# Token stage: routing weights, row copies and shared-expert gating interleaved on ScalarE and VectorE, with merge and the next chunk's low split reordered

A Trainium2 kernel in raw Bass, reviewed for correctness before it was run.

## The reference

~~~python
import numpy as np
import jax
import jax.numpy as jnp
def _softmax(x, axis=-1):
    return jax.nn.softmax(x, axis=axis)
def _gelu(x):
    return jax.nn.gelu(x, approximate=True)
def _silu(x):
    return jax.nn.silu(x)
def _sigmoid(x):
    return jax.nn.sigmoid(x)
def _layernorm(x, axis=-1, eps=1e-05):
    m = jnp.mean(x, axis=axis, keepdims=True)
    v = jnp.var(x, axis=axis, keepdims=True)
    return (x - m) / jnp.sqrt(v + eps)
def _scatter_add(tgt, idx, src, axis=0):
    return tgt.at[idx].add(src)
def _segment_sum(src, seg, n):
    return jax.ops.segment_sum(src, seg, n)
kernel_name = 'mk_adaln_d1_jaxref_r4_9f3fa3'
def setup_inputs(seed: int=0):
    np.random.seed(seed)
    _w = jnp.asarray
    def _L0_attn_setup():
        import jax, jax.numpy as jnp
        import numpy as np
        DIM = 256
        HID = 1024
        NUM_HEADS = 4
        WINDOW = 128
        NUM_PM = 64
        NEG = -1e+30
        def _swa(x_in, wq, wk, wv, wo):
            B, S, D = x_in.shape
            h, dh = (NUM_HEADS, D // NUM_HEADS)
            q = (x_in @ wq.T).reshape(B, S, h, dh).transpose(0, 2, 1, 3)
            k = (x_in @ wk.T).reshape(B, S, h, dh).transpose(0, 2, 1, 3)
            v = (x_in @ wv.T).reshape(B, S, h, dh).transpose(0, 2, 1, 3)
            i = jnp.arange(S)[:, None]
            j = jnp.arange(S)[None, :]
            mask = (j <= i) & (j > i - WINDOW)
            logits = jnp.einsum('bhqd,bhkd->bhqk', q, k) / np.sqrt(dh).astype(np.float32)
            logits = jnp.where(mask, logits, NEG)
            attn = jax.nn.softmax(logits, axis=-1)
            out = jnp.einsum('bhqk,bhkd->bhqd', attn, v)
            out = out.transpose(0, 2, 1, 3).reshape(B, S, D)
            return out @ wo.T
        def _mlp(w1, b1, w2, b2, x):
            return jax.nn.silu(x @ w1.T + b1) @ w2.T + b2
        key = jax.random.key(seed)
        ks = jax.random.split(key, 12)
        B, S = (2, 512)
        sc = 0.02
        n = lambda k, shape, s=sc: jax.random.normal(k, shape, jnp.float32) * s
        return {'x': n(ks[0], (B, S, DIM), 1.0), 'mem': n(ks[1], (NUM_PM, DIM), 1.0), 'wq': n(ks[2], (DIM, DIM)), 'wk': n(ks[3], (DIM, DIM)), 'wv': n(ks[4], (DIM, DIM)), 'wo': n(ks[5], (DIM, DIM)), 'w1': n(ks[6], (HID, DIM)), 'b1': jnp.zeros((HID,), jnp.float32), 'w2': n(ks[7], (DIM, HID)), 'b2': jnp.zeros((DIM,), jnp.float32), 'lin1': n(ks[8], (DIM, DIM)), 'lin2': n(ks[9], (DIM, DIM)), 'alpha': jnp.float32(0.0001), 'theta': jnp.float32(0.0001)}
    _L0_attn_in = _L0_attn_setup()
    def _L0_ffn_setup():
        import jax, jax.numpy as jnp
        import numpy as np
        TOPK = 8
        NUM_EXPERTS = 64
        FFN = 768
        CAPACITY = 160
        def _swiglu(x, w1, w2):
            h = x @ w1.T
            x1, x2 = jnp.split(h, 2, axis=-1)
            return x1 * jax.nn.silu(x2) @ w2.T
        key = jax.random.key(seed)
        ks = jax.random.split(key, 6)
        B, S, H = (1, 128, 256)
        scale = 0.02
        return {'hidden_states': jax.random.normal(ks[0], (B, S, H), jnp.float32), 'wg': jax.random.normal(ks[1], (NUM_EXPERTS, H), jnp.float32) * scale, 'shared_w1': jax.random.normal(ks[2], (2 * FFN, H), jnp.float32) * scale, 'shared_w2': jax.random.normal(ks[3], (H, FFN), jnp.float32) * scale, 'expert_w1': jax.random.normal(ks[4], (NUM_EXPERTS, 2 * FFN, H), jnp.float32) * scale, 'expert_w2': jax.random.normal(ks[5], (NUM_EXPERTS, H, FFN), jnp.float32) * scale}
    _L0_ffn_in = _L0_ffn_setup()
    _L0_c = _w((lambda *s: np.random.randn(*s).astype(np.float32) * 0.05)(1, 256))
    _L0_wmod = _w((lambda *s: np.random.randn(*s).astype(np.float32) * 0.05)(256, 6 * 256) * 256 ** (-0.5))
    _d = {'L0_attn_x': _L0_attn_in['x'], 'L0_attn_mem': _L0_attn_in['mem'], 'L0_attn_wq': _L0_attn_in['wq'], 'L0_attn_wk': _L0_attn_in['wk'], 'L0_attn_wv': _L0_attn_in['wv'], 'L0_attn_wo': _L0_attn_in['wo'], 'L0_attn_w1': _L0_attn_in['w1'], 'L0_attn_b1': _L0_attn_in['b1'], 'L0_attn_w2': _L0_attn_in['w2'], 'L0_attn_b2': _L0_attn_in['b2'], 'L0_attn_lin1': _L0_attn_in['lin1'], 'L0_attn_lin2': _L0_attn_in['lin2'], 'L0_attn_alpha': _L0_attn_in['alpha'], 'L0_attn_theta': _L0_attn_in['theta'], 'L0_ffn_wg': _L0_ffn_in['wg'], 'L0_ffn_shared_w1': _L0_ffn_in['shared_w1'], 'L0_ffn_shared_w2': _L0_ffn_in['shared_w2'], 'L0_ffn_expert_w1': _L0_ffn_in['expert_w1'], 'L0_ffn_expert_w2': _L0_ffn_in['expert_w2'], 'L0_c': _L0_c, 'L0_wmod': _L0_wmod}
    _x0 = _d['L0_attn_x']
    _d['L0_attn_x'] = jax.random.normal(jax.random.fold_in(jax.random.key(seed), 1), (1, 4096, 256), dtype=_x0.dtype)
    del _x0
    return _d
def reference(L0_attn_x, L0_attn_mem, L0_attn_wq, L0_attn_wk, L0_attn_wv, L0_attn_wo, L0_attn_w1, L0_attn_b1, L0_attn_w2, L0_attn_b2, L0_attn_lin1, L0_attn_lin2, L0_attn_alpha, L0_attn_theta, L0_ffn_wg, L0_ffn_shared_w1, L0_ffn_shared_w2, L0_ffn_expert_w1, L0_ffn_expert_w2, L0_c, L0_wmod):
    def _L0_attn_ref(x, mem, wq, wk, wv, wo, w1, b1, w2, b2, lin1, lin2, alpha, theta):
        import jax, jax.numpy as jnp
        import numpy as np
        DIM = 256
        HID = 1024
        NUM_HEADS = 4
        WINDOW = 128
        NUM_PM = 64
        NEG = -1e+30
        def _swa(x_in, wq, wk, wv, wo):
            B, S, D = x_in.shape
            h, dh = (NUM_HEADS, D // NUM_HEADS)
            q = (x_in @ wq.T).reshape(B, S, h, dh).transpose(0, 2, 1, 3)
            k = (x_in @ wk.T).reshape(B, S, h, dh).transpose(0, 2, 1, 3)
            v = (x_in @ wv.T).reshape(B, S, h, dh).transpose(0, 2, 1, 3)
            i = jnp.arange(S)[:, None]
            j = jnp.arange(S)[None, :]
            mask = (j <= i) & (j > i - WINDOW)
            logits = jnp.einsum('bhqd,bhkd->bhqk', q, k) / np.sqrt(dh).astype(np.float32)
            logits = jnp.where(mask, logits, NEG)
            attn = jax.nn.softmax(logits, axis=-1)
            out = jnp.einsum('bhqk,bhkd->bhqd', attn, v)
            out = out.transpose(0, 2, 1, 3).reshape(B, S, D)
            return out @ wo.T
        def _mlp(w1, b1, w2, b2, x):
            return jax.nn.silu(x @ w1.T + b1) @ w2.T + b2
        B, S, D = x.shape
        pm = jnp.broadcast_to(mem[None], (B, NUM_PM, D))
        x_in = jnp.concatenate([pm, x], axis=1)
        out_swa = _swa(x_in, wq, wk, wv, wo)
        k_flat = x_in.reshape(-1, D)
        v_flat = out_swa.reshape(-1, D)
        def loss_fn(params):
            pred = _mlp(*params, k_flat)
            return 0.5 * jnp.sum((pred - v_flat) ** 2)
        grads = jax.grad(loss_fn)((w1, b1, w2, b2))
        upd = jax.tree_util.tree_map(lambda p, g: (1.0 - alpha) * p - theta * g, (w1, b1, w2, b2), grads)
        out_mem = _mlp(*upd, k_flat).reshape(x_in.shape)
        g1 = jax.nn.sigmoid(out_swa @ lin1.T)
        g2 = jax.nn.sigmoid(out_mem @ lin2.T)
        out_merged = g1 * out_swa + g2 * out_mem
        return out_merged[:, NUM_PM:, :]
    def _L0_ffn_ref(hidden_states, wg, shared_w1, shared_w2, expert_w1, expert_w2):
        import jax, jax.numpy as jnp
        import numpy as np
        TOPK = 8
        NUM_EXPERTS = 64
        FFN = 768
        CAPACITY = 160
        def _swiglu(x, w1, w2):
            h = x @ w1.T
            x1, x2 = jnp.split(h, 2, axis=-1)
            return x1 * jax.nn.silu(x2) @ w2.T
        B, S, H = hidden_states.shape
        T = B * S
        x = hidden_states.reshape(T, H)
        shared_out = _swiglu(x, shared_w1, shared_w2)
        logits = x.astype(jnp.float32) @ wg.T
        gates = jax.nn.softmax(logits, axis=-1)
        w_topk, idx_topk = jax.lax.top_k(gates, TOPK)
        denom = jnp.maximum(w_topk.sum(-1, keepdims=True), jnp.finfo(jnp.float32).eps)
        w_topk = w_topk / denom
        A = T * TOPK
        flat_e = idx_topk.reshape(A)
        flat_w = w_topk.reshape(A)
        flat_t = jnp.repeat(jnp.arange(T), TOPK)
        order = jnp.argsort(flat_e)
        se, st, sw = (flat_e[order], flat_t[order], flat_w[order])
        counts = jnp.zeros(NUM_EXPERTS, jnp.int32).at[flat_e].add(1)
        starts = jnp.cumsum(counts) - counts
        rank = jnp.arange(A) - starts[se]
        valid = rank < CAPACITY
        buf = jnp.zeros((NUM_EXPERTS, CAPACITY, H), x.dtype).at[se, rank].set(x[st], mode='drop')
        h = jnp.einsum('ech,efh->ecf', buf, expert_w1)
        x1, x2 = jnp.split(h, 2, axis=-1)
        out = jnp.einsum('ecf,ehf->ech', x1 * jax.nn.silu(x2), expert_w2)
        y = out[se, jnp.clip(rank, 0, CAPACITY - 1)]
        y = jnp.where(valid[:, None], y * sw[:, None].astype(y.dtype), 0.0)
        combined = jnp.zeros((T, H), x.dtype).at[st].add(y)
        return (shared_out + combined).reshape(B, S, H)
    x = L0_attn_x
    mod = (_silu(L0_c) @ L0_wmod).reshape(L0_c.shape[0], 6, 1, -1)
    sa, ca, ga, sb, cb, gb = (mod[:, 0], mod[:, 1], mod[:, 2], mod[:, 3], mod[:, 4], mod[:, 5])
    ga = (2 * (ga >= 0) - 1) * jnp.maximum(jnp.abs(ga), 0.25)
    gb = (2 * (gb >= 0) - 1) * jnp.maximum(jnp.abs(gb), 0.25)
    h = _layernorm(x, axis=-1) * (1 + ca) + sa
    x = x + ga * _L0_attn_ref(h, L0_attn_mem, L0_attn_wq, L0_attn_wk, L0_attn_wv, L0_attn_wo, L0_attn_w1, L0_attn_b1, L0_attn_w2, L0_attn_b2, L0_attn_lin1, L0_attn_lin2, L0_attn_alpha, L0_attn_theta)
    h = _layernorm(x, axis=-1) * (1 + cb) + sb
    x = x + gb * _L0_ffn_ref(h, L0_ffn_wg, L0_ffn_shared_w1, L0_ffn_shared_w2, L0_ffn_expert_w1, L0_ffn_expert_w2)
    return x
_drawn_inputs = setup_inputs
def setup_inputs(seed=0):
    import zlib
    import numpy as np
    out = dict(_drawn_inputs(seed))
    spreads = {'L0_attn_b1': (0.0, 0.523), 'L0_attn_b2': (0.0, 0.724)}
    factors = {'L0_attn_mem': 8.0,
     'L0_attn_wq': 8.0,
     'L0_attn_wk': 8.0,
     'L0_attn_wv': 8.0,
     'L0_attn_wo': 8.0,
     'L0_attn_w1': 4.804,
     'L0_attn_w2': 4.613,
     'L0_attn_lin1': 64.0,
     'L0_attn_lin2': 8.0,
     'L0_ffn_wg': 64.0,
     'L0_ffn_shared_w1': 40.708,
     'L0_ffn_shared_w2': 41.822,
     'L0_ffn_expert_w1': 64.0,
     'L0_ffn_expert_w2': 64.0,
     'L0_c': 3.033,
     'L0_wmod': 3.056}
    for name, (base, spread) in spreads.items():
        noise = np.random.default_rng([zlib.crc32(name.encode()), seed]).standard_normal(out[name].shape)
        drawn = base * np.exp(spread * noise) if base else spread * noise
        out[name] = jnp.asarray(drawn.astype(out[name].dtype))
    for name, factor in factors.items():
        out[name] = (out[name] * factor).astype(out[name].dtype)
    return out
~~~

## The kernel before

This version passed the check below.

Parts that the change does not touch are left out, as marked.

~~~python
from contextlib import ExitStack
import concourse.bass as bass
from concourse import mybir
F32 = mybir.dt.float32
F32R = mybir.dt.float32r
BF16 = mybir.dt.bfloat16
I32 = mybir.dt.int32
U32 = mybir.dt.uint32
ALU = mybir.AluOpType
ACT = mybir.ActivationFunctionType
AX = mybir.AxisListType.X
P = 128
D = 256
DC = D // P
HID = 1024
HC = HID // P
HEADS = 4
DH = D // HEADS
MEM = 64
TOKENS = 4096
TILES = TOKENS // P
CH = 512
TPC = CH // P
CHUNKS = TOKENS // CH
E = 64
TOPK = 8
FFN = 768
FC = FFN // P
CAP = 160
CAP_B = CAP - P
ROW = D + 2
NEG = -1e30
EPS = 1e-5
F32_EPS = 1.1920929e-07
OFF_LIST = 20000
HEAD_AT = [0, 2, 1, 3]
# ... lines 37 to 51 left out
class Sems:
    def __init__(self, nc, prefix):
        self.nc, self.prefix, self.made = nc, prefix, {}
    def __call__(self, name):
        if name not in self.made:
            self.made[name] = self.nc.alloc_semaphore(self.prefix + name)
# ... lines 58 to 61 left out
RSQRT_STEPS = 3
RSQRT_OPS = 3 + 3 * RSQRT_STEPS
# ... lines 64 to 76 left out
def shared_buffers(nc, ctx, inner):
    def sb(where, name, shape, dt=F32):
        return where.enter_context(nc.sbuf_tensor(name, shape, dt))
# ... lines 80 to 89 left out
def memory_stage(nc, T, buf, psum, S):
    with ExitStack() as ctx:
        def sb(name, shape, dt=F32):
            return ctx.enter_context(nc.sbuf_tensor("a_" + name, shape, dt))
# ... lines 94 to 163 left out
        LAST = TILES
        DW_BANK = (1, 2, 3, 4, 5, 6, 7, 0)
# ... lines 166 to 171 left out
        def _(sp):
# ... lines 173 to 187 left out
            sp.dma_start(x_in[1][:], x_rows[0:P, :]).then_inc(S("x_in1"), 16)
            for c in range(2, CHUNKS):
                sp.wait_ge(S("stats"), c - 1)
                sp.dma_start(x_pre[c % 2][:], x_chunks[c]).then_inc(S(f"x_pre{c % 2}"), 16)
# ... lines 192 to 217 left out
            slots = T["slots"].rearrange("(e r) d -> r e d", e=E)
            fill_b = fill[:, :].unsqueeze(1).to_broadcast([P, E, ROW])
            sp.dma_start(slots[0:P], fill_b).then_inc(S("slots_out"), 16)
            sp.dma_start(T["out"][TOKENS:TOKENS + P, :], fill[:, 0:D]).then_inc(S("spare_out"), 16)
# ... lines 222 to 230 left out
        def _(pool):
# ... lines 232 to 273 left out
            def body(n, more):
                pool.wait_ge(S("prec"), n + 1)
                pool.tensor_tensor(prob[:], prob[:], prec[:].unsqueeze(2).to_broadcast([P, HEADS, 2 * P]),
                                   ALU.mult).then_inc(S("prob"), 1)
                pool.wait_ge(S("sg"), n + 1)
# ... lines 279 to 308 left out
        def _(act):
            act.wait_ge(S("cond_in"), 16)
            act.activation(cond_s[:], cond[:], ACT.Sigmoid).then_inc(S("cond_s"), 1)
            for name, raw, high in (("wv", wv_raw, wv[0]), ("w1", dW1T, w1T[0]), ("w2T", dW2, w2T[0]),
                                    ("w2n", w2n_raw, w2n[0])):
                act.wait_ge(S(name + "_in"), 16)
                act.copy(flat(high[:]), flat(raw[:])).then_inc(S("w_high"), 1)
            def turned(n):
                act.wait_ge(S("xT_mm"), n + 1)
                wait_past(act, S("qk_mm"), n)
                wait_past(act, S("xT_out"), (n - 1) * 16)
                act.copy(flat(xT[:]), bank(6, D)).then_inc(S("xT"), 1)
                wait_past(act, S("z_mm"), 2 * n)
                act.copy(flat(xTs[0][:]), bank(6, D)).then_inc(S("xT_high"), 1)
            def error_high(m):
                act.wait_ge(S("e"), m + 1)
                wait_past(act, S("dW_mm"), 8 * m)
                act.copy(es[0][:], e[:]).then_inc(S("e_high"), 1)
                act.wait_ge(S("eT_mm"), m + 1)
                wait_past(act, S("dh_mm"), 2 * m)
                act.copy(flat(eT[0][:]), bank(2, D)).then_inc(S("eT_high"), 1)
                wait_past(act, S("swaT_out"), (m - 1) * 16)
                act.copy(flat(swaT[:]), psum[2][:, D:2 * D]).then_inc(S("swaT"), 1)
            def dz_high(m):
                wait_past(act, S("dW_mm"), 8 * m)
                for g in range(2):
                    act.wait_ge(S("dz"), 2 * m + g + 1)
                    act.copy(dzs[0][:, g * CH:(g + 1) * CH], dz[:, g * CH:(g + 1) * CH]).then_inc(S("dz_high"), 1)
            def body(n, p, more):
                act.wait_ge(S("v_mm"), n + 1)
                wait_past(act, S("o_mm"), n)
                if not known(n, 1):
                    act.wait_ge(S("kv_zero"), 1)
                act.copy(v[:, p, :], bank(1, D)).then_inc(S("v"), 1)
                if known(n, 1):
                    error_high(n - 1)
                act.wait_ge(S("npeak"), n + 1)
                wait_past(act, S("probT_mm"), 2 * n)
                for s in range(HEADS):
                    ins = act.activation(prob[:, s, :], logit[:, s, :], ACT.Exp, bias=npeak[:, s:s + 1],
                                         accum_out=psums[:, s:s + 1])
                ins.then_inc(S("prob_exp"), 1)
                act.wait_ge(S("zb"), 2 * n + 2)
# ... lines 352 to 356 left out
                wait_past(act, S("dW_mm"), 8 * n - 8)
                act.copy(xms[p][0][:], xm[:]).then_inc(S("xm_high"), 1)
                act.wait_ge(S("h"), n + 1)
                act.copy(hsp[p][0][:], h[:]).then_inc(S("h_high"), 1)
                act.wait_ge(S("probT_mm"), 2 * n + 2)
                wait_past(act, S("o_mm"), n)
                act.copy(flat(probT[:, 2:4, :, :]), bank(2)).then_inc(S("probT_hi"), 1)
                for g in range(2):
                    act.wait_ge(S("hT_mm"), 2 * n + g + 1)
                    wait_past(act, S("pred_mm"), n)
                    act.copy(flat(hT[0][:, 4 * g:4 * g + 4, :]), bank(3 + g)).then_inc(S("hT_high"), 1)
                if more:
                    turned(n + 1)
                act.wait_ge(S("swa_mm"), n + 1)
                wait_past(act, S("eT_mm"), n)
                wait_past(act, S("e"), n)
                act.copy(swa[:], psum[7][:, D:2 * D]).then_inc(S("swa"), 1)
            turned(0)
            body(0, 0, True)
# ... lines 376 to 384 left out
            act.wait_ge(S("w1_new"), 1)
            act.copy(flat(w1T[0][:]), flat(dW1T[:])).then_inc(S("w_high"), 1)
            for g in range(4):
                act.wait_ge(S("w2T_mm"), g + 1)
                act.copy(flat(w2T[0][:, 2 * g:2 * g + 2, :]), bank(g)).then_inc(S("w_high"), 1)
        @block.vector
        def _(dve):
            for c in range(CHUNKS):
                dve.wait_ge(S(f"x_pre{c % 2}"), 16 * (c // 2 + 1))
                for t in range(TPC):
# ... lines 395 to 408 left out
                if c == 2:
# ... lines 410 to 412 left out
                    ins.then_inc(S("mod_copied"), 1)
            dve.wait_ge(S("stats"), CHUNKS)
            for t in range(TILES):
                ins = dve.bn_aggr(moments[:, t, :], stats[:, t, :])
# ... lines 417 to 483 left out
            def body(n, p, mask, loads):
# ... lines 485 to 493 left out
                for s in range(HEADS):
                    wait_past(dve, S("prob_exp"), n)
                    wait_apart(dve, S("s_mm"), 2 * n + s // 2 + 1, S("passed_dve"))
                    ins = dve.tensor_tensor_reduce(
                        out=logit[:, s, :], in0=psum[3 + s // 2][:, (s % 2) * D:(s % 2 + 1) * D], in1=masks[:, mask, :],
                        scale=float(DH) ** -0.5, scalar=-3e38, op0=ALU.add, op1=ALU.max, accum_out=peak[:, s:s + 1])
                    if s % 2:
                        ins.then_inc(S("peak"), 1)
# ... lines 502 to 753 left out
def token_stage(nc, T, buf, psum, S):
    with ExitStack() as ctx:
        def sb(name, shape, dt=F32):
            return ctx.enter_context(nc.sbuf_tensor("b_" + name, shape, dt))
# ... lines 758 to 782 left out
        half = sb("half", [P, TPC])
        hm = sb("hm", [P, TPC, D])
        hT = sb("hT", [P, DC, CH])
        hTs = split("hT", [P, DC, CH])
        lg = sb("lg", [P, TPC, E])
        lmax = sb("lmax", [P, TPC])
        gate = sb("gate", [P, TPC, E])
        gsum = sb("gsum", [P, TPC])
        grec = sb("grec", [P, TPC])
        top = sb("top", [P, TPC, TOPK])
        rest = sb("rest", [P, TPC, E])
        chosen = sb("chosen", [P, TPC, E])
# ... lines 795 to 798 left out
        fits = sb("fits", [P, TPC, E])
        slot = sb("slot", [P, TPC, E])
        slot8 = sb("slot8", [P, TPC, TOPK])
        off = sb("off", [P, TPC, TOPK])
        index = sb("index", [P, TPC, TOPK], U32)
        picked = sb("picked", [P, TOPK, E])
        w8 = sb("w8", [P, TPC, TOPK])
        row = sb("row", [P, 2, TOPK, ROW])
        sil = [sb(f"sil{p}", [P, CH]) for p in range(2)]
        def bank(b, n=CH):
# ... lines 809 to 811 left out
        def wide(a, n):
            return a.unsqueeze(2).to_broadcast([P, TPC, n])
        def rows_of(a):
            return a.unsqueeze(1).to_broadcast([P, TPC, D])
        def block_of(a, k):
            return a[:, :, k * P:(k + 1) * P]
# ... lines 818 to 820 left out
        base = g2
        s1_raw = row[:].rearrange("p a b c -> p (a b c)")[:, 0:DC * 2 * FFN]
        x_rows = T["x"].rearrange("(c t p) d -> p (c t) d", p=P, t=TPC)
        xT_tiles = T["xT"].rearrange("(c t p) d -> p (c t) d", p=P, t=TPC)
        swaT_tiles = T["swaT"].rearrange("(c t p) d -> p (c t) d", p=P, t=TPC)
        out_rows = T["out"][0:TOKENS, :].rearrange("(c t p) d -> p (c t) d", p=P, t=TPC)
        BANK_Z = range(8)
        BANK_SH = [2, 3, 4, 5, 6, 7, 0, 1, 2, 3, 4, 5]
        block = ctx.enter_context(nc.Block())
        @block.sync
        def _(sp):
            def tiles(c):
                return bass.ds(c * TPC, TPC)
            def load_xT(c):
                wait_past(sp, S("xT_low"), c)
                sp.dma_start(xT[:], xT_tiles[:, tiles(c), :]).then_inc(S("xT_in"), 16)
            def load_swaT(c):
                wait_past(sp, S("parts"), c)
                sp.dma_start(swaT[:], swaT_tiles[:, tiles(c), :]).then_inc(S("swaT_in"), 16)
            def load(c):
                wait_past(sp, S("x2"), c)
                sp.dma_start(x[:], x_rows[:, tiles(c), :]).then_inc(S("x_in"), 16)
            def store(c):
                sp.wait_ge(S("base"), 2 * c)
                sp.dma_start(out_rows[:, tiles(c - 1), :], base[:]).then_inc(S("base_out"), 16)
            load_xT(0)
            sp.dma_start(s1_raw, T["s1T"].rearrange("p k n -> p (k n)")).then_inc(S("s1_in"), 16)
            load_swaT(0)
            sp.dma_start(linT[:], T["linT"]).then_inc(S("lin_in"), 16)
            sp.dma_start(wgT[:], T["wgT"]).then_inc(S("wg_in"), 16)
            sp.dma_start(s2T[:], T["s2T"]).then_inc(S("s2_in"), 16)
            load(0)
            load_xT(1)
            load_xT(2)
            load_swaT(1)
            load(1)
            with sp.Fori(1, CHUNKS - 2) as c:
                load_xT(c + 2)
                load_swaT(c + 1)
                store(c)
                load(c + 1)
            load_swaT(CHUNKS - 1)
            store(CHUNKS - 2)
            load(CHUNKS - 1)
            store(CHUNKS - 1)
            store(CHUNKS)
            sp.wait_ge(S("base_out"), 16 * CHUNKS)
        @block.gpsimd
        def _(pool):
            pool.memset(before[:], 1.0)
            pool.memset(every[:], 1.0)
            pool.memset(carry[:], 0.0).then_inc(S("set"), 1)
            pool.wait_ge(S("set"), 1)
            pool.affine_select(out=before[:], in_=before[:], compare_op=ALU.is_gt, fill=0.0, base=0,
                               pattern=[[1, P]], channel_multiplier=-1)
            pool.iota(slot_base[:], pattern=[[CAP, E]], base=1, channel_multiplier=0,
                      allow_small_or_imprecise_dtypes=True)
            pool.iota(token[:], pattern=[[P, TPC]], base=0, channel_multiplier=1).then_inc(S("route_const"), 1)
            def scatter(c):
                pool.wait_ge(S("index"), c)
                for t in range(TPC):
                    wait_apart(pool, S("row_part"), (c - 1) * TPC + t + 1, S("passed_pool"))
                    pool.tensor_copy(row[:, t % 2, :, D + 1:D + 2].bitcast(I32),
                                     token[:, t:t + 1].unsqueeze(1).to_broadcast([P, TOPK, 1])).then_inc(S("row"), 1)
                    wait_apart(pool, S("row"), (c - 1) * TPC + t + 1, S("passed_pool"))
                    for k in range(TOPK):
                        pool.indirect_dma_start(
                            out=T["slots"], out_offset=bass.IndirectOffsetOnAxis(ap=index[:, t, k:k + 1], axis=0),
                            in_=row[:, t % 2, k, :], in_offset=None,
                            bounds_check=last_slot, oob_is_err=False).then_inc(S(f"row_out{t % 2}"), 16)
                pool.tensor_scalar(token[:], token[:], float(CH), None, ALU.add).then_inc(S("token"), 1)
                pool.wait_ge(S("token"), c)
            last_slot = pool.to_reg(E * CAP - 1)
            scatter(1)
            with pool.Fori(2, CHUNKS + 1) as c:
                scatter(c)
            pool.wait_ge(S("row_out0"), CHUNKS * TPC // 2 * TOPK * 16)
            pool.wait_ge(S("row_out1"), CHUNKS * TPC // 2 * TOPK * 16)
        @block.scalar
        def _(act):
            def late(c):
                for g in range(2):
                    act.wait_ge(S("hT_mm"), 2 * c - 1 + g)
                    act.copy(hT[:, :, g * D:(g + 1) * D],
                             bank(g).rearrange("p (k t) -> p k t", k=DC)).then_inc(S("hT"), 1)
                act.wait_ge(S("hT"), 2 * c)
                act.copy(flat(hTs[0][:]), flat(hT[:])).then_inc(S("hT_high"), 1)
                act.wait_ge(S("lg"), c)
                act.activation(gate[:], lg[:], ACT.Exp).then_inc(S("gate_exp"), 1)
            def late_rows(c):
                for t in range(TPC):
                    act.wait_ge(S("w8"), (c - 1) * TPC + t + 1)
                    wait_past(act, S(f"row_out{t % 2}"), ((c - 1) * 2 + t // 2) * TOPK * 16)
                    act.copy(row[:, t % 2, :, 0:D], hm[:, t, :].unsqueeze(1).to_broadcast([P, TOPK, D]))
                    act.copy(row[:, t % 2, :, D:D + 1], w8[:, t, :].unsqueeze(2)).then_inc(S("row_part"), 1)
            def late_silu(c):
                for j in range(FC):
                    act.wait_ge(S("sh_mm"), (c - 1) * 2 * FC + 2 * j + 1)
                    wait_past(act, S("gT"), (c - 1) * FC + max(j - 1, 0))
                    act.activation(sil[j % 2][:], bank(BANK_SH[2 * j]), ACT.Silu).then_inc(S("sil"), 1)
            def x_high(c):
                act.wait_ge(S("xT_in"), 16 * (c + 1))
                wait_past(act, S("z_mm"), c * HC)
                act.copy(xTs[0][:], xT[:]).then_inc(S("xT_high"), 1)
            def body(c, after, more):
                for j in range(HC + 1):
                    if j < HC:
                        act.wait_ge(S("z_mm"), c * HC + j + 1)
                        wait_past(act, S("so_mm"), 2 * (c - 1))
                        act.activation(hidden[:, j, :], bank(BANK_Z[j]), ACT.Silu, bias=b1c[:, j:j + 1])\
                           .then_inc(S("h2"), 1)
                    if j > 0:
                        act.wait_ge(S("h2"), c * HC + j)
                        wait_past(act, S("om_mm"), 2 * c)
                        act.copy(h2[0][:, j - 1, :], hidden[:, j - 1, :]).then_inc(S("h2_high"), 1)
                if after:
                    late(c)
                if more:
                    x_high(c + 1)
                for g, (dst, banks) in enumerate(((g1, (5, 6)), (g2, (7, 0)))):
                    for m in range(DC):
                        act.wait_ge(S("lin_mm"), c * 4 + 2 * g + m + 1)
                        wait_past(act, S("mT_mm"), 2 * c)
                        if g == 1:
                            wait_past(act, S("base_out"), (c - 1) * 16)
                        act.activation(block_of(dst, m), by_tile(bank(banks[m])), ACT.Sigmoid)\
                           .then_inc(S("gated"), 1)
                if after:
                    late_silu(c)
                    late_rows(c)
            x_high(0)
            act.wait_ge(S("s1_in"), 16)
            act.copy(flat(s1T[0][:]), s1_raw).then_inc(S("s1_high"), 1)
            body(0, False, True)
            body(1, True, True)
            with act.Fori(2, CHUNKS - 1) as c:
                body(c, True, True)
            body(CHUNKS - 1, True, False)
            late(CHUNKS)
            late_silu(CHUNKS)
            late_rows(CHUNKS)
        @block.vector
        def _(dve):
            dve.wait_ge(S("route_const"), 1)
            def low(out, raw, high):
                return dve.tensor_tensor(out, raw, high.bitcast(F32), ALU.subtract)
            def x_low(c):
                dve.wait_ge(S("xT_high"), c + 1)
                low(xTs[1][:], xT[:], xTs[0][:]).then_inc(S("xT_low"), 1)
            def h2_low(c):
                for g in range(4):
                    dve.wait_ge(S("h2_high"), c * HC + 2 * g + 2)
                    part = slice(2 * g, 2 * g + 2)
                    low(flat(h2[1][:, part, :]), flat(hidden[:, part, :]), flat(h2[0][:, part, :]))\
                        .then_inc(S("h2_low"), 1)
            def route(c):
                lp = bank(2, TPC * E).rearrange("p (t e) -> p t e", t=TPC)
                dve.wait_ge(S("gate_mm"), c)
                dve.tensor_reduce(lmax[:], lp, AX, ALU.max).then_inc(S("lmax"), 1)
                dve.wait_ge(S("lmax"), c)
                dve.tensor_tensor(lg[:], lp, wide(lmax[:], E), ALU.subtract).then_inc(S("lg"), 1)
                dve.wait_ge(S("hT_high"), c)
                low(flat(hTs[1][:]), flat(hT[:]), flat(hTs[0][:])).then_inc(S("hT_low"), 1)
                dve.wait_ge(S("gate_exp"), c)
                dve.tensor_reduce(gsum[:], gate[:], AX, ALU.add).then_inc(S("gsum"), 1)
                dve.wait_ge(S("gsum"), c)
                dve.reciprocal(grec[:], gsum[:]).then_inc(S("grec"), 1)
                dve.wait_ge(S("grec"), c)
                dve.tensor_tensor(gate[:], gate[:], wide(grec[:], E), ALU.mult).then_inc(S("gate"), 1)
                wait_apart(dve, S("gate"), c, S("passed_dve"))
                for t in range(TPC):
                    ins = dve.max(top[:, t, :], gate[:, t, :])
                ins.then_inc(S("top"), 1)
                wait_apart(dve, S("top"), c, S("passed_dve"))
                for t in range(TPC):
                    dve.match_replace(out=rest[:, t, :], in_to_replace=top[:, t, :], in_values=gate[:, t, :],
                                      imm_value=-1.0)
                dve.tensor_reduce(wsum[:], top[:], AX, ALU.add).then_inc(S("rest"), 1)
                dve.wait_ge(S("rest"), c)
                dve.tensor_scalar(wsum[:], wsum[:], F32_EPS, None, ALU.max)
                dve.tensor_scalar(chosen_b[:], rest[:], 0.0, None, ALU.is_lt)
                dve.tensor_scalar(chosen[:], rest[:], 0.0, None, ALU.is_lt).then_inc(S("chosen"), 1)
                dve.wait_ge(S("chosen"), c)
                dve.reciprocal(wrec[:], wsum[:]).then_inc(S("wrec"), 1)
                dve.wait_ge(S("wrec"), c)
                dve.tensor_tensor(gate[:], gate[:], wide(wrec[:], E), ALU.mult).then_inc(S("weight"), 1)
            def slots_of(c):
                dve.wait_ge(S("rank_mm"), c)
                for t in range(TPC):
                    wait_past(dve, S("carry"), (c - 1) * TPC + t)
                    dve.tensor_tensor(rank[:, t, :], psum[1][:, D + t * E:D + (t + 1) * E], carry[:], ALU.add)\
                       .then_inc(S("rank"), 1)
                    dve.wait_ge(S("rank"), (c - 1) * TPC + t + 1)
                    dve.tensor_tensor(carry[:], carry[:], psum[1][:, t * E:(t + 1) * E], ALU.add)\
                       .then_inc(S("carry"), 1)
                dve.scalar_tensor_tensor(out=fits[:], in0=rank[:], scalar=float(CAP), in1=chosen[:],
                                         op0=ALU.is_lt, op1=ALU.mult)
                dve.tensor_tensor(slot[:], rank[:], slot_base[:].unsqueeze(1).to_broadcast([P, TPC, E]), ALU.add)\
                   .then_inc(S("fits"), 1)
                dve.wait_ge(S("fits"), c)
                dve.tensor_tensor(slot[:], slot[:], fits[:], ALU.mult).then_inc(S("slot"), 1)
                wait_apart(dve, S("slot"), c, S("passed_dve"))
                for t in range(TPC):
                    ins = dve.max(slot8[:, t, :], slot[:, t, :])
                ins.then_inc(S("slot8"), 1)
                dve.wait_ge(S("slot8"), c)
                dve.tensor_scalar(off[:], slot8[:], 1.0, float(OFF_LIST), ALU.is_lt, ALU.mult).then_inc(S("off"), 1)
                dve.wait_ge(S("off"), c)
                wait_past(dve, S("row_out0"), (c - 1) * 2 * TOPK * 16)
                wait_past(dve, S("row_out1"), (c - 1) * 2 * TOPK * 16)
                dve.scalar_tensor_tensor(out=index[:], in0=slot8[:], scalar=-1.0, in1=off[:], op0=ALU.add,
                                         op1=ALU.add).then_inc(S("index"), 1)
                dve.wait_ge(S("weight"), c)
                wait_past(dve, S("row_part"), (c - 1) * TPC)
                for t in range(TPC):
                    wait_past(dve, S("w8"), (c - 1) * TPC + t)
                    for k in range(TOPK):
                        ins = dve.scalar_tensor_tensor(out=picked[:, k, :], in0=slot[:, t, :],
                                                       scalar=slot8[:, t, k:k + 1], in1=gate[:, t, :],
                                                       op0=ALU.is_equal, op1=ALU.mult, accum_out=w8[:, t, k:k + 1])
                    ins.then_inc(S("w8"), 1)
            def merge(c):
                dve.wait_ge(S("gated"), 4 * c + 2)
                dve.tensor_tensor(g1[:], g1[:], swaT[:], ALU.mult)
                dve.wait_ge(S("gated"), 4 * c + 4)
                dve.tensor_tensor(g2[:], g2[:], om[:], ALU.mult).then_inc(S("parts"), 1)
                dve.wait_ge(S("parts"), c + 1)
                dve.tensor_tensor(g1[:], g1[:], g2[:], ALU.add).then_inc(S("merged"), 1)
            def shared(c):
                for j in range(FC):
                    dve.wait_ge(S("sil"), (c - 1) * FC + j + 1)
                    dve.wait_ge(S("sh_mm"), (c - 1) * 2 * FC + 2 * j + 2)
                    wait_past(dve, S("so_mm"), (c - 1) * 2)
                    dve.tensor_tensor(gT[:, j, :], bank(BANK_SH[2 * j + 1]), sil[j % 2][:], ALU.mult)\
                       .then_inc(S("gT"), 1)
            def base_rows(c):
                for g in range(2):
                    dve.wait_ge(S("so_mm"), 2 * c - 1 + g)
                    wait_past(dve, S("base_out"), (c - 1) * 16)
                    dve.tensor_tensor(base[:, 2 * g:2 * g + 2, :], bank(6 + g).rearrange("p (t d) -> p t d", t=2),
                                      mod[:, 5, :].unsqueeze(1).to_broadcast([P, 2, D]), ALU.mult)\
                       .then_inc(S("base_raw"), 1)
                    dve.wait_ge(S("base_raw"), 2 * c - 1 + g)
                    dve.tensor_tensor(base[:, 2 * g:2 * g + 2, :], base[:, 2 * g:2 * g + 2, :],
                                      x2[:, 2 * g:2 * g + 2, :], ALU.add).then_inc(S("base"), 1)
            def residual(c):
                dve.wait_ge(S("x_in"), 16 * (c + 1))
                for g in range(2):
                    dve.wait_ge(S("mT_mm"), 2 * c + g + 1)
                    if g == 0:
                        wait_past(dve, S("base"), 2 * c)
                    dve.tensor_tensor(x2[:, 2 * g:2 * g + 2, :], bank(2 + g).rearrange("p (t d) -> p t d", t=2),
                                      mod[:, 2, :].unsqueeze(1).to_broadcast([P, 2, D]), ALU.mult)\
                       .then_inc(S("x2_raw"), 1)
                dve.wait_ge(S("x2_raw"), 2 * c + 2)
                dve.tensor_tensor(x2[:], x2[:], x[:], ALU.add).then_inc(S("x2"), 1)
                dve.wait_ge(S("x2"), c + 1)
                for t in range(TPC):
                    ins = dve.bn_stats(stats[:, t, :], x2[:, t, :])
                ins.then_inc(S("stats"), 1)
                wait_apart(dve, S("stats"), c + 1, S("passed_dve"))
                for t in range(TPC):
                    ins = dve.bn_aggr(moments[:, t, :], stats[:, t, :])
                ins.then_inc(S("moments"), 1)
                dve.wait_ge(S("moments"), c + 1)
                inverse_sqrt(dve, S("rstd"), c, rstd[:], moments[:, :, 1], half[:])
                wait_past(dve, S("hT_mm"), 2 * c)
                wait_past(dve, S("row_part"), c * TPC)
                for t in range(TPC):
                    ins = dve.tensor_scalar(hm[:, t, :], x2[:, t, :], moments[:, t, 0:1], rstd[:, t:t + 1],
                                            ALU.subtract, ALU.mult)
                ins.then_inc(S("hn"), 1)
                dve.wait_ge(S("hn"), c + 1)
                dve.tensor_tensor(hm[:], hm[:], rows_of(mod[:, 4, :]), ALU.mult).then_inc(S("hscaled"), 1)
                dve.wait_ge(S("hscaled"), c + 1)
                dve.tensor_tensor(hm[:], hm[:], rows_of(mod[:, 3, :]), ALU.add).then_inc(S("hm"), 1)
            def body(c, after, more):
                h2_low(c)
                if after:
                    route(c)
                for m in range(DC):
                    dve.wait_ge(S("om_mm"), 2 * c + m + 1)
                    wait_past(dve, S("parts"), c)
                    dve.tensor_scalar(block_of(om, m), by_tile(bank(3 + m)), b2c[:, m:m + 1], None, ALU.add)\
                       .then_inc(S("om"), 1)
                if after:
                    slots_of(c)
                if more:
                    x_low(c + 1)
                merge(c)
                if after:
                    shared(c)
                    base_rows(c)
                residual(c)
            x_low(0)
            dve.wait_ge(S("s1_high"), 1)
            low(flat(s1T[1][:]), s1_raw, flat(s1T[0][:])).then_inc(S("s1_low"), 1)
            body(0, False, True)
            body(1, True, True)
            with dve.Fori(2, CHUNKS - 1) as c:
                body(c, True, True)
            body(CHUNKS - 1, True, False)
            route(CHUNKS)
            slots_of(CHUNKS)
            shared(CHUNKS)
            base_rows(CHUNKS)
        @block.tensor
        def _(pe):
            def turn(out, src):
                return nc.tensor.transpose(out, src, ident[:])
            def gates(c):
                pe.wait_ge(S("hm"), c)
                for g in range(2):
                    for b in range(4):
                        k, t = b // 2, 2 * g + b % 2
                        ins = turn(psum[g][:, b * P:(b + 1) * P], hm[:, t, k * P:(k + 1) * P])
                    ins.then_inc(S("hT_mm"), 1)
                pe.wait_ge(S("hT"), 2 * c)
                for t in range(TPC):
                    for k in range(DC):
                        ins = mm(psum[2][:, t * E:(t + 1) * E], hT[:, k, t * P:(t + 1) * P], wgT[:, k, :],
                                 k == 0, k == DC - 1)
                ins.then_inc(S("gate_mm"), 1)
            def ranks(c):
                pe.wait_ge(S("chosen"), c)
                flat = chosen_b[:].rearrange("p t e -> p (t e)")
                mm(psum[1][:, 0:TPC * E], every[:], flat, True, True)
                mm(psum[1][:, D:D + TPC * E], before[:], flat, True, True).then_inc(S("rank_mm"), 1)
            def shared(c, tail):
                for i in range(2 * FC):
                    j, part = i // 2, i % 2
                    if i == 0:
                        pe.wait_ge(S("lg"), c)
                        pe.wait_ge(S("hT_low"), c)
                    if not tail:
                        if i == 1:
                            pe.wait_ge(S("om"), 2 * c + 2)
                        if i in (3, 4, 5, 6):
                            pe.wait_ge(S("gated"), 4 * c + i - 2)
                    if i == 7:
                        pe.wait_ge(S("carry"), c * TPC)
                    if i >= 8:
                        pe.wait_ge(S("gT"), (c - 1) * FC + (i - 8) // 2 + 1)
                    col = (FC + j if part == 0 else j) * P
                    for k in range(DC):
                        ins = mm_split(nc, bank(BANK_SH[i]), cut(s1T, slice(None), k, slice(col, col + P)),
                                       cut(hTs, slice(None), k, slice(None)), k == 0, k == DC - 1)
                    ins.then_inc(S("sh_mm"), 1)
                pe.wait_ge(S("gT"), c * FC)
                for g in range(2):
                    for t in range(2):
                        for k in range(FC):
                            ins = mm(psum[6 + g][:, t * D:(t + 1) * D], gT[:, k, (2 * g + t) * P:(2 * g + t + 1) * P],
                                     s2T[:, k, :], k == 0, k == FC - 1)
                    ins.then_inc(S("so_mm"), 1)
            def body(c, after):
                pe.wait_ge(S("xT_low"), c + 1)
                for j in range(HC):
                    if j in (2, 3):
                        wait_past(pe, S("x2_raw"), 2 * c - 3 + j)
                    if j == 6 and after:
                        wait_past(pe, S("base_raw"), 2 * c - 2)
                    for k in range(DC):
                        ins = mm_split(nc, bank(BANK_Z[j]), cut(w1T, slice(None), k, slice(j * P, (j + 1) * P)),
                                       [block_of(a, k) for a in xTs], k == 0, k == DC - 1)
                    ins.then_inc(S("z_mm"), 1)
                pe.wait_ge(S("h2"), c * HC + 3)
                if after:
                    gates(c)
                pe.wait_ge(S("h2"), c * HC + 5)
                for m in range(DC):
                    for k in range(HC):
# ... lines 1193 to 1208 left out
                if after:
                    ranks(c)
                    shared(c, False)
                pe.wait_ge(S("merged"), c + 1)
                for g in range(2):
# ... lines 1214 to 1222 left out
            body(1, True)
            with pe.Fori(2, CHUNKS) as c:
                body(c, True)
            gates(CHUNKS)
            ranks(CHUNKS)
            shared(CHUNKS, True)
def expert_stage(nc, T, buf, psum, S):
    with ExitStack() as ctx:
        def sb(name, shape, dt=F32):
            return ctx.enter_context(nc.sbuf_tensor("c_" + name, shape, dt))
# ... lines 1233 to 1243 left out
        H = FC // 2
        Y_BANK = (5, 7)
# ... lines 1246 to 1273 left out
        def _(act):
            def y_cols(n):
                for m in range(DC):
                    act.wait_ge(S("y_mm"), n + 1)
                    wait_past(act, S("yR_mm"), n)
                    ins = act.copy(yT[:, m, :], psum[Y_BANK[m]][:, 0:CAP])
                ins.then_inc(S("yT"), 1)
            def step(n, q, rows_in, weights_in):
                p = q % 2
                act.wait_ge(S("xT_mm"), n + 1)
                wait_past(act, S("h_mm"), (n - 1) * 4)
                act.copy(flat(xT[p][:]), psum[0][:, 0:DC * CAP]).then_inc(S("xT"), 1)
                if not isinstance(n, int) or n >= 1:
                    y_cols(n - 1)
# ... lines 1288 to 1379 left out
def build(nc, T):
# ... lines 1381 to 1384 left out
    with ExitStack() as ctx:
        psum = [ctx.enter_context(nc.psum_tensor(f"bank{b}", [P, CH], F32)) for b in range(8)]
# ... lines 1387 to 1391 left out
def kernel(**inputs):
# ... lines 1393 to 1426 left out
    T = {k: nc.dram_tensor("in_" + k, v.shape, mybir.dt.from_np(v.dtype), kind="ExternalInput").ap()
         for k, v in arrays.items()}
    T["out"] = nc.dram_tensor("out_rows", (TOKENS + CAP, D), F32, kind="ExternalOutput").ap()
    T["xT"] = nc.dram_tensor("xT_tiles", (TOKENS, D), F32, kind="Internal").ap()
    T["swaT"] = nc.dram_tensor("swaT_tiles", (TOKENS, D), F32, kind="Internal").ap()
    T["slots"] = nc.dram_tensor("slots", (E * CAP, ROW), F32, kind="Internal").ap()
# ... lines 1433 to 1436 left out
~~~

## The change

The change aims to keep the tensor engine fed during the shared-expert matmuls. ScalarE now emits the row copies for the scatter between Silu activations, through `late_row` inside `late_shared`. VectorE computes each tile's routing weights in `weights_of`, just before each of the first four `gT` products. `shared(c)` moves ahead of `merge(c)`, so that `gT` is ready as soon as `sh_mm` allows, and `x_low(c + 1)` moves behind `merge(c)`.

~~~diff
--- before.py
+++ after.py
@@ -906,19 +906,22 @@
                 act.wait_ge(S("hT"), 2 * c)
                 act.copy(flat(hTs[0][:]), flat(hT[:])).then_inc(S("hT_high"), 1)
                 act.wait_ge(S("lg"), c)
                 act.activation(gate[:], lg[:], ACT.Exp).then_inc(S("gate_exp"), 1)
-            def late_rows(c):
-                for t in range(TPC):
-                    act.wait_ge(S("w8"), (c - 1) * TPC + t + 1)
-                    wait_past(act, S(f"row_out{t % 2}"), ((c - 1) * 2 + t // 2) * TOPK * 16)
-                    act.copy(row[:, t % 2, :, 0:D], hm[:, t, :].unsqueeze(1).to_broadcast([P, TOPK, D]))
-                    act.copy(row[:, t % 2, :, D:D + 1], w8[:, t, :].unsqueeze(2)).then_inc(S("row_part"), 1)
-            def late_silu(c):
+            def late_row(c, t):
+                act.wait_ge(S("w8"), (c - 1) * TPC + t + 1)
+                wait_past(act, S(f"row_out{t % 2}"), ((c - 1) * 2 + t // 2) * TOPK * 16)
+                act.copy(row[:, t % 2, :, 0:D], hm[:, t, :].unsqueeze(1).to_broadcast([P, TOPK, D]))
+                act.copy(row[:, t % 2, :, D:D + 1], w8[:, t, :].unsqueeze(2)).then_inc(S("row_part"), 1)
+            def late_shared(c):
                 for j in range(FC):
                     act.wait_ge(S("sh_mm"), (c - 1) * 2 * FC + 2 * j + 1)
                     wait_past(act, S("gT"), (c - 1) * FC + max(j - 1, 0))
                     act.activation(sil[j % 2][:], bank(BANK_SH[2 * j]), ACT.Silu).then_inc(S("sil"), 1)
+                    if j in (1, 3):
+                        late_row(c, j // 2)
+                late_row(c, 2)
+                late_row(c, 3)
             def x_high(c):
                 act.wait_ge(S("xT_in"), 16 * (c + 1))
                 wait_past(act, S("z_mm"), c * HC)
                 act.copy(xTs[0][:], xT[:]).then_inc(S("xT_high"), 1)
@@ -945,10 +948,9 @@
                             wait_past(act, S("base_out"), (c - 1) * 16)
                         act.activation(block_of(dst, m), by_tile(bank(banks[m])), ACT.Sigmoid)\
                            .then_inc(S("gated"), 1)
                 if after:
-                    late_silu(c)
-                    late_rows(c)
+                    late_shared(c)
             x_high(0)
             act.wait_ge(S("s1_in"), 16)
             act.copy(flat(s1T[0][:]), s1_raw).then_inc(S("s1_high"), 1)
             body(0, False, True)
@@ -956,10 +958,9 @@
             with act.Fori(2, CHUNKS - 1) as c:
                 body(c, True, True)
             body(CHUNKS - 1, True, False)
             late(CHUNKS)
-            late_silu(CHUNKS)
-            late_rows(CHUNKS)
+            late_shared(CHUNKS)
         @block.vector
         def _(dve):
             dve.wait_ge(S("route_const"), 1)
             def low(out, raw, high):
@@ -1029,17 +1030,18 @@
                 wait_past(dve, S("row_out0"), (c - 1) * 2 * TOPK * 16)
                 wait_past(dve, S("row_out1"), (c - 1) * 2 * TOPK * 16)
                 dve.scalar_tensor_tensor(out=index[:], in0=slot8[:], scalar=-1.0, in1=off[:], op0=ALU.add,
                                          op1=ALU.add).then_inc(S("index"), 1)
-                dve.wait_ge(S("weight"), c)
-                wait_past(dve, S("row_part"), (c - 1) * TPC)
-                for t in range(TPC):
-                    wait_past(dve, S("w8"), (c - 1) * TPC + t)
-                    for k in range(TOPK):
-                        ins = dve.scalar_tensor_tensor(out=picked[:, k, :], in0=slot[:, t, :],
-                                                       scalar=slot8[:, t, k:k + 1], in1=gate[:, t, :],
-                                                       op0=ALU.is_equal, op1=ALU.mult, accum_out=w8[:, t, k:k + 1])
-                    ins.then_inc(S("w8"), 1)
+            def weights_of(c, t):
+                if t == 0:
+                    dve.wait_ge(S("weight"), c)
+                    wait_past(dve, S("row_part"), (c - 1) * TPC)
+                wait_past(dve, S("w8"), (c - 1) * TPC + t)
+                for k in range(TOPK):
+                    ins = dve.scalar_tensor_tensor(out=picked[:, k, :], in0=slot[:, t, :],
+                                                   scalar=slot8[:, t, k:k + 1], in1=gate[:, t, :],
+                                                   op0=ALU.is_equal, op1=ALU.mult, accum_out=w8[:, t, k:k + 1])
+                ins.then_inc(S("w8"), 1)
             def merge(c):
                 dve.wait_ge(S("gated"), 4 * c + 2)
                 dve.tensor_tensor(g1[:], g1[:], swaT[:], ALU.mult)
                 dve.wait_ge(S("gated"), 4 * c + 4)
@@ -1047,8 +1049,10 @@
                 dve.wait_ge(S("parts"), c + 1)
                 dve.tensor_tensor(g1[:], g1[:], g2[:], ALU.add).then_inc(S("merged"), 1)
             def shared(c):
                 for j in range(FC):
+                    if j < TPC:
+                        weights_of(c, j)
                     dve.wait_ge(S("sil"), (c - 1) * FC + j + 1)
                     dve.wait_ge(S("sh_mm"), (c - 1) * 2 * FC + 2 * j + 2)
                     wait_past(dve, S("so_mm"), (c - 1) * 2)
                     dve.tensor_tensor(gT[:, j, :], bank(BANK_SH[2 * j + 1]), sil[j % 2][:], ALU.mult)\
@@ -1104,13 +1108,13 @@
                     dve.tensor_scalar(block_of(om, m), by_tile(bank(3 + m)), b2c[:, m:m + 1], None, ALU.add)\
                        .then_inc(S("om"), 1)
                 if after:
                     slots_of(c)
+                    shared(c)
+                merge(c)
                 if more:
                     x_low(c + 1)
-                merge(c)
                 if after:
-                    shared(c)
                     base_rows(c)
                 residual(c)
             x_low(0)
             dve.wait_ge(S("s1_high"), 1)
~~~

## The check

The check is the build for the chip, then a run in the instruction-level simulator with its race detector on. The run must end, and the outputs must be finite and agree with the reference within bounds. The ways it can end:

A. it passes
B. a data race: two accesses to the same memory (SBUF, PSUM or DRAM) that nothing orders, a PSUM bank conflict among them
C. a semaphore race: a wait that different increments can meet, or an increment or clear that is not ordered with a wait and can change what the wait sees
D. deadlock or hang: instructions wait on each other for ever, whether the build finds the cycle, the simulator stops, or the run times out
E. NaN or inf turns up in an output or on the way
F. wrong values: finite, but they differ from the reference by more than the check allows
G. a read of memory that was never written or still holds another tile's data, or an access out of bounds
H. the build refuses the kernel: no space, an operand or instruction that the hardware rules do not allow, or a check of the builder such as low-precision accumulation
I. the chip stops the program with an error

## The review, before the run

**Deadlock, ScalarE against VectorE.**
- VectorE runs w8(0), gT0, w8(1), gT1, and so on.
- ScalarE runs silu 0, silu 1, row 0, silu 2, silu 3, row 1, silu 4, silu 5, row 2, row 3.
- Row 0 needs w8 = 4(c-1)+1, which is produced before gT0. Silu 2 needs gT = 6(c-1)+1. Row 1 needs w8 = 4(c-1)+2, which precedes gT1. No cycle.
- Rows 0 and 1 need only the previous chunk's `row_out`. Row 2 needs the scatter of this chunk's t=0, which needs `index` (done in `slots_of`) and the first `row_part`.

**Deadlock, PE.** `shared(c, False)` waits for `lg`, `hT_low`, `om`, `gated`, `carry` and `gT`. All come before `merge(c)` on VectorE, or before `late_shared` on ScalarE. `merged` is waited for only after `so_mm`. Safe.

**SP.** `load_xT(c+2)` waits for `xT_low`, now signalled after `parts`. `load_swaT(c+1)` waits for `parts`. Both come from the same VectorE body, so swapping them closes no loop.

**Counts.** `w8` and `row_part` still rise by 4 per chunk, and `sil` and `gT` by 6. The tail runs `late_shared(CHUNKS)` beside `shared(CHUNKS)`, so w8 reaches 32.

**Buffers.**
- `sil[j % 2]`: silu j waits for gT 0..j-2. Safe.
- `w8`: `row_part` is waited for at t == 0. `picked`: the `w8` wait is kept per t.
- `gate`, `slot` and `slot8` are not rewritten until the next chunk, after `weights_of`.
- `hm`: `residual` still waits for `row_part` c*TPC.
- `row`: the `row_out` waits are unchanged.

**PSUM.** The waits before reuse of banks 2 to 5 (gT), 5, 6, 7, 0 (`gated`), 3 and 4 (`om`) and 1 (`carry`) are unchanged. `merge` and `x_low` touch no PSUM.

**Least trusted: g2, which is also `base`.** The stage sets `base = g2`. `merge(c)` ends with `dve.tensor_tensor(g1[:], g1[:], g2[:], ALU.add).then_inc(S("merged"), 1)`, which reads all of g2. `base_rows(c)` then writes `base[:, 2 * g:2 * g + 2, :]`.

In the old order `shared(c)` stood between them. The add preceded the gT products, PE waited for `gT` c*FC before `so_mm`, and `base_rows` waited for `so_mm`. That chain ordered the add's read before the write.

In the new order all six gT increments come before `merge`. `so_mm` = 2c-1 can therefore be reached while the add is pending or running. The other waits in between do not help:
- `xT_high` c+2 comes from ScalarE's `x_high(c+1)`, which does not depend on `merged`.
- `base_out` (c-1)*16 belongs to the previous store.
- The `parts` wait precedes the add.
- Nobody on VectorE waits for `merged`.

For g=0 the write over `base[:, 0:2, :]` has only program order behind the add. At c = CHUNKS-1 not even `x_low` lies between. The g=1 half is covered by the wait on the first `base_raw`. The earliest exposure is c=1, since chunk 0 runs no `base_rows`.

Whether program order is enough depends on how strictly same-engine pairs are judged. The Trainium skill's VectorE page warns that the drain between ops does not make a same-engine read-after-write safe; this pair is write-after-read. The code itself guards such pairs elsewhere:
- `dve.wait_ge(S("rank"), ...)` before `carry` is overwritten.
- `wait_past(dve, S("base"), 2 * c)` before x2 is overwritten, where the reader is VectorE's own add.
- `wait_past(dve, S("w8"), ...)`, purely for rewriting `picked`.

The last two have no other visible purpose, and no unguarded same-engine pair on VectorE is visible in the version that passed. This suggests that the detector requires a semaphore here. If it accepts program order, values come out right, since the add runs first.

**Numerics, shapes, build.** Same operations and operands, only reordered; no new allocation.

Chances: A 0.33, B 0.58, C 0.02, D 0.03, E 0.005, F 0.015, G 0.01, H 0.005, I 0.005.

Forecast: B

## The result

The version failed with a data race.

~~~text
RaceCondition: Single-core race (core 0)
WRITE(b_g2) without proper synchronization with prior op READ(b_g2) which is DVE instruction #1496, but this WRITE is only synchronized with DVE instructions through #1495.
Prior Instruction I-3974 : DVE TensorTensor wait:S[b_parts]>=2 out=[dt.float32@b_g1_set:[[1024, 128], [1, 1024]]] in=[dt.float32@b_g1_set:[[1024, 128], [1, 1024]], dt.float32@b_g2_set:[[1024, 128], [1, 1024]]] op=AluOpType.add  update:S[b_merged]++1
Current Instruction I-3978 : DVE TensorTensor wait:S[b_so_mm]>=1 out=[dt.float32@b_g2_set:[[1024, 128], [1, 512]]] in=[dt.float32@bank6_set:[[512, 128], [1, 512]], dt.float32@mod_set+1280:[[1536, 128], [0, 2], [1, 256]]] op=AluOpType.mult  update:S[b_base_raw]++1
~~~

## The repair

A later version passed the same check. Against the failing version:

~~~diff
--- before.py
+++ after.py
@@ -1051,19 +1051,20 @@
             def shared(c):
                 for j in range(FC):
                     if j < TPC:
                         weights_of(c, j)
                     dve.wait_ge(S("sil"), (c - 1) * FC + j + 1)
                     dve.wait_ge(S("sh_mm"), (c - 1) * 2 * FC + 2 * j + 2)
                     wait_past(dve, S("so_mm"), (c - 1) * 2)
                     dve.tensor_tensor(gT[:, j, :], bank(BANK_SH[2 * j + 1]), sil[j % 2][:], ALU.mult)\
                        .then_inc(S("gT"), 1)
-            def base_rows(c):
+            def base_rows(c, merges):
+                dve.wait_ge(S("merged"), merges)
                 for g in range(2):
                     dve.wait_ge(S("so_mm"), 2 * c - 1 + g)
                     wait_past(dve, S("base_out"), (c - 1) * 16)
                     dve.tensor_tensor(base[:, 2 * g:2 * g + 2, :], bank(6 + g).rearrange("p (t d) -> p t d", t=2),
                                       mod[:, 5, :].unsqueeze(1).to_broadcast([P, 2, D]), ALU.mult)\
                        .then_inc(S("base_raw"), 1)
                     dve.wait_ge(S("base_raw"), 2 * c - 1 + g)
                     dve.tensor_tensor(base[:, 2 * g:2 * g + 2, :], base[:, 2 * g:2 * g + 2, :],
                                       x2[:, 2 * g:2 * g + 2, :], ALU.add).then_inc(S("base"), 1)
@@ -1108,32 +1109,32 @@
                     dve.tensor_scalar(block_of(om, m), by_tile(bank(3 + m)), b2c[:, m:m + 1], None, ALU.add)\
                        .then_inc(S("om"), 1)
                 if after:
                     slots_of(c)
                     shared(c)
                 merge(c)
                 if more:
                     x_low(c + 1)
                 if after:
-                    base_rows(c)
+                    base_rows(c, c + 1)
                 residual(c)
             x_low(0)
             dve.wait_ge(S("s1_high"), 1)
             low(flat(s1T[1][:]), s1_raw, flat(s1T[0][:])).then_inc(S("s1_low"), 1)
             body(0, False, True)
             body(1, True, True)
             with dve.Fori(2, CHUNKS - 1) as c:
                 body(c, True, True)
             body(CHUNKS - 1, True, False)
             route(CHUNKS)
             slots_of(CHUNKS)
             shared(CHUNKS)
-            base_rows(CHUNKS)
+            base_rows(CHUNKS, CHUNKS)
         @block.tensor
         def _(pe):
             def turn(out, src):
                 return nc.tensor.transpose(out, src, ident[:])
             def gates(c):
                 pe.wait_ge(S("hm"), c)
                 for g in range(2):
                     for b in range(4):
                         k, t = b // 2, 2 * g + b % 2
@@ -1164,22 +1165,23 @@
                     if i == 7:
                         pe.wait_ge(S("carry"), c * TPC)
                     if i >= 8:
                         pe.wait_ge(S("gT"), (c - 1) * FC + (i - 8) // 2 + 1)
                     col = (FC + j if part == 0 else j) * P
                     for k in range(DC):
                         ins = mm_split(nc, bank(BANK_SH[i]), cut(s1T, slice(None), k, slice(col, col + P)),
                                        cut(hTs, slice(None), k, slice(None)), k == 0, k == DC - 1)
                     ins.then_inc(S("sh_mm"), 1)
-                pe.wait_ge(S("gT"), c * FC)
                 for g in range(2):
                     for t in range(2):
                         for k in range(FC):
+                            if g == 0 and t == 0:
+                                pe.wait_ge(S("gT"), (c - 1) * FC + max(k, 2) + 1)
                             ins = mm(psum[6 + g][:, t * D:(t + 1) * D], gT[:, k, (2 * g + t) * P:(2 * g + t + 1) * P],
                                      s2T[:, k, :], k == 0, k == FC - 1)
                     ins.then_inc(S("so_mm"), 1)
             def body(c, after):
                 pe.wait_ge(S("xT_low"), c + 1)
                 for j in range(HC):
                     if j in (2, 3):
                         wait_past(pe, S("x2_raw"), 2 * c - 3 + j)
                     if j == 6 and after:
~~~

## Which parts matter

Each of these was run through the same check:

- only the part of the repair at lines 1173 to 1173 (from `pe.wait_ge(S("gT"), c * FC)`) of the failing version: failed with a data race ("PsumBankConflict: PSUM bank conflict (core 0): PE WRITE(bank6) and the earlier Activation READ(bank6) both use PSUM bank 6, partitions 0-31, and nothing orders them: the earlier instruction is Activation instruction #690 and engine PE is only synchronized with Activation instructions through #687. Two engines may not access one 2048-byte PSUM bank within the same 32-partition quadrant at the same time, reads included and whether or not their bytes overlap (here partitions 0-127 on Activation and 0-127 on PE): the bank is one single-ported RAM per partiti")
- only the part of the repair at lines 1177 to 1177 (from `ins = mm(psum[6 + g][:, t * D:(t + 1) * D], gT[:, k, (2 * g + t) * P:(`) of the failing version: failed with a data race, as before
- the repair without its part at lines 1173 to 1173 (from `pe.wait_ge(S("gT"), c * FC)`) of the failing version: passed the check
- the repair without its part at lines 1177 to 1177 (from `ins = mm(psum[6 + g][:, t * D:(t + 1) * D], gT[:, k, (2 * g + t) * P:(`) of the failing version: failed with a data race ("PsumBankConflict: PSUM bank conflict (core 0): PE WRITE(bank6) and the earlier Activation READ(bank6) both use PSUM bank 6, partitions 0-31, and nothing orders them: the earlier instruction is Activation instruction #690 and engine PE is only synchronized with Activation instructions through #687. Two engines may not access one 2048-byte PSUM bank within the same 32-partition quadrant at the same time, reads included and whether or not their bytes overlap (here partitions 0-127 on Activation and 0-127 on PE): the bank is one single-ported RAM per partiti")

## Why

**Fault.** `base = g2` makes the two names one buffer. `merge(c)` ends with `dve.tensor_tensor(g1[:], g1[:], g2[:], ALU.add).then_inc(S("merged"), 1)`, which reads all of it. `base_rows(c)` then writes `base[:, 2 * g:2 * g + 2, :]`. No VectorE instruction waits for `merged`.

**Why it was ordered before.** The old body ran `merge(c)` and then `shared(c)`. The add therefore preceded the `gT` products in VectorE's queue. PE waited with `pe.wait_ge(S("gT"), c * FC)` before the matmuls that raise `so_mm`, and `base_rows` waits for `so_mm`. So the write was synchronised with a VectorE instruction later than the add.

**What the change broke.** Now `shared(c)` runs before `merge(c)`. All six `gT` increments of the chunk precede the add, so `so_mm` proves nothing about it. `x_low(c + 1)`, which may lie between, waits only for `xT_high`.

**The message.** The reader waits for `b_parts` >= 2. `merge(c)` waits for c + 1, so c = 1. The writer waits for `b_so_mm` >= 1. With 2 * c - 1 + g, that is c = 1, g = 0. Chunk 0 runs no `base_rows`, so this is the first exposed chunk.

The add is #1496 and the write is synchronised only through #1495. That fits the preceding g2 product, which raises `parts`. The add itself waited for `parts`, so VectorE's knowledge stops one instruction short.

**What removes it.** The new line is `dve.wait_ge(S("merged"), merges)` at the head of `base_rows`, with `base_rows(c, c + 1)` in the body. After `merge(c)` the count is c + 1, so chunk 1 waits for 2. The increment is on the add itself, so this is a real ordering of the read before the write and not a silencing. It cannot hang, because the increment comes earlier in the same queue.

In the tail `merges` is CHUNKS = 8, the final count. That wait looks redundant by reading: the tail's `gT` products follow the last add, and `residual` waits for `mT_mm`, which PE appears to raise after its own wait for `merged` (the lines that raise it are left out). Leaving out the tail wait was not run.

**What does not matter.** The two PE parts have nothing to do with the fault.
- Adding only the per-k wait failed as before.
- The repair that kept the old wait `pe.wait_ge(S("gT"), c * FC)` passed. There the added waits, at most (c - 1) * FC + 6 = c * FC, are implied by the old one.

By that reasoning the `merged` wait alone, with PE untouched, should be enough. That exact combination was not run.

**The second race in the part runs.** Dropping the old PE wait without adding the new one opens a conflict of its own in bank 6. `BANK_SH[4]` is 6, so the Silu of j = 2 reads it. The last `gT` wait in the `sh_mm` loop, at i = 11, reaches only (c - 1) * FC + 2, which covers j = 0 and 1.

The message agrees if #687 is the Silu of j = 1: the two copies of `late_row` follow, then the Silu of j = 2 as #690. The new wait starts at `max(k, 2) + 1` = 3 and covers j = 2. So the two PE parts belong together: the removal without the addition failed the check.

**Not settled.** The message names one race. That the failing version holds no unrelated ones is suggested by the repaired version passing, not shown.

## On a chip

Nothing shown proves harm on a chip. Both instructions run on VectorE in program order and the pair is a write after a read; the Trainium skill's "VectorE: DVE Perf Modes" page reports stale data for a read after a write with no semaphore, and calls the drain a start-to-start gap rather than a fence. Stale or overwritten operands are therefore neither shown nor excluded; what is certain is the checker's objection.

## The review in hindsight

The review forecast B and named the pair the tool reported: the add that reads g2 and the g = 0 write through `base`, first exposed at c = 1.

The deciding step was to treat `base = g2` as one buffer and ask what had ordered its reader and writer before the move. It traced add, `gT`, `so_mm`, `base_rows`, and saw that "In the new order all six gT increments come before `merge`". It then closed the other candidates (`xT_high`, `base_out`, `parts`) one at a time, and noted that no VectorE instruction waits for `merged`.

Its remaining doubt was whether program order on one engine counts. It answered that from the code's own habits: waits on `rank` and `base` that guard a rewrite after a read on the same engine, and on `w8`, which guards a rewrite of `picked` after a write (nothing shown reads `picked`). The run confirmed this reading.

## What to carry to other kernels

When a step moves past another on one engine, list the waits that used to order its reads and writes only transitively, through another engine's semaphore, and check that each chain still passes through the moved instruction. Follow aliases such as `base = g2`, because the two names hide the pair. In this check program order on VectorE did not order a rewrite after a read; a wait on the reader's own increment did. When one wide wait is replaced by finer ones, check which bank reuses the wide one also covered.
